# A change to a kernel

A Trainium2 kernel in raw Bass. Each change is traced through the code before it is run; then its result is given, and at the end why.

## The inputs

From the reference program:

~~~python
kernel_name = 'mk_adaln_d2_jaxref_r8_e52c53'
~~~

The reference program's inputs, by name, type and shape:

~~~text
L0_attn_hidden_states: float32 [2, 1024, 256]
L0_attn_W_qkvz: float32 [256, 12288]
L0_attn_W_ba: float32 [256, 64]
L0_attn_conv_w: float32 [8192, 4]
L0_attn_dt_bias: float32 [32]
L0_attn_A_log: float32 [32]
L0_attn_norm_weight: float32 [128]
L0_attn_W_out: float32 [4096, 256]
L0_ffn_W_up: float32 [256, 256]
L0_ffn_W_down: float32 [256, 256]
L0_ffn_W_gate: float32 [8, 256]
L0_ffn_W_expert: float32 [256, 256]
L0_c: float32 [2, 256]
L0_wmod: float32 [256, 1536]
L1_attn_Wq: float32 [256, 256]
L1_attn_bq: float32 [256]
L1_attn_Wk: float32 [256, 64]
L1_attn_bk: float32 [64]
L1_attn_Wv: float32 [256, 64]
L1_attn_bv: float32 [64]
L1_attn_Wo: float32 [256, 256]
L1_attn_bo: float32 [256]
L1_ffn_gate_w: float32 [256, 8]
L1_ffn_w_gate: float32 [8, 256, 176]
L1_ffn_w_up: float32 [8, 256, 176]
L1_ffn_w_down: float32 [8, 176, 256]
L1_c: float32 [2, 256]
L1_wmod: float32 [256, 1536]
~~~

## The kernel

This version passes the check below. Parts that the changes do not touch are left out, as marked.

~~~python
from contextlib import ExitStack
import numpy as np
import concourse.bass as bass
from concourse import mybir
F32 = mybir.dt.float32
BF16 = mybir.dt.bfloat16
I32 = mybir.dt.int32
U32 = mybir.dt.uint32
ALU = mybir.AluOpType
ACT = mybir.ActivationFunctionType
AX = mybir.AxisListType
P = 128
# ... lines 13 to 15 left out
T = 1024
CH = T // P
HK = 16
RATIO = 2
# ... lines 20 to 25 stand in the diff
EPS = 1e-6
def half(x, level, second):
    s = 1 << level
    return x.rearrange("p (q two s) -> p q two s", two=2, s=s)[:, :, int(second), :]
class Shared:
    pass
def wait_apart(eng, sh, s, value):
    eng.wait_ge(s, value)
    eng.sem_inc(sh.apart, 1)
def setup_phase(nc, A, sh, sem):
    with ExitStack() as ctx:
        def sb(name, shape, dt=F32):
            return ctx.enter_context(nc.sbuf_tensor(name, shape, dt))
# ... lines 39 to 46 left out
        loaded, c_e, c_s, c_r, mods, gates_ps, gates_sb, done, sgn = (
            sem(n) for n in ("set_loaded", "set_cexp", "set_csilu", "set_crep", "set_mods", "set_gps",
                             "set_gsb", "set_done", "set_sign"))
        block = ctx.enter_context(nc.Block())
        count = [0]
        @block.sync
        def _(sp):
            loads = [
# ... lines 55 to 66 stand in the diff
            act.activation(c_exp[:], c_t[:].rearrange("p l k b -> p (l k b)"), ACT.Exp, scale=-1.0).then_inc(c_e, 1)
        @block.tensor
        def _(pe):
            pe.wait_ge(loaded, n_loaded)
# ... lines 71 to 124 left out
def ln_phase(nc, A, sh, sem):
    with ExitStack() as ctx:
        def sb(name, shape, dt=F32):
            return ctx.enter_context(nc.sbuf_tensor(name, shape, dt))
# ... lines 129 to 143 left out
        (loaded, st, mv, veps, rs, nm, tr, ht, ba_mm, ba_sb, neg, vec, cum, ex) = (
            sem(n) for n in ("ln_loaded", "ln_st", "ln_mvs", "ln_veps", "ln_rs", "ln_nm", "ln_trs", "ln_ht",
                             "ln_bamm", "ln_basb", "gt_neg", "gt_vec", "gt_cum", "gt_exp"))
        h_out = [sem(f"ln_hout{b}") for b in range(B)]
        ident = sh.masks[:, 0:P]
# ... lines 149 to 161 left out
        def _(dve):
            with dve.Fori(0, CH) as c:
                for b in range(B):
                    n = c * B + b
                    xt = sh.x[:, bass.ds(c, 1), b, :]
# ... lines 167 to 169 left out
                for b in range(B):
                    n = c * B + b
                    xt = sh.x[:, bass.ds(c, 1), b, :]
# ... lines 173 to 198 left out
            for kh in range(HK):
                ins = dve.tensor_tensor(hbr(w1)[:, kh], ba[:, kh, :, :, 1, :].rearrange("p c b r -> p (c b) r"),
# ... lines 201 to 215 left out
            for kh in range(HK):
                ins = dve.scalar_tensor_tensor(hbr(g_flat[:])[:, kh], hbr(w0)[:, kh], -1.0,
# ... lines 218 to 277 left out
def delta_phase(nc, A, sh, sem):
    with ExitStack() as ctx:
        def sb(name, shape, dt=F32):
            return ctx.enter_context(nc.sbuf_tensor(name, shape, dt))
        raw = sb("raw", [P, 4, B, T + 3])
# ... lines 283 to 289 left out
        conv = sb("conv", [P, 4, B, P])
        qkv = [sb(f"qkv{p}", [P, 4, B, P]) for p in range(2)]
# ... lines 292 to 297 left out
        g_below = sb("g_below", [P, M, P])
        decay = sb("decay", [P, M, P])
        kkq = sb("kkq", [P, 2, B, P])
# ... lines 301 to 308 stand in the diff
        k_dec = [sb(f"k_dec{p}", [P, B, RATIO, P]) for p in range(2)]
        v_beta = sb("v_beta", [P, M, P])
        rhs = sb("rhs", [P, M, P])
        u = sb("u", [P, M, P])
        qs = sb("qs", [P, M, P])
# ... lines 314 to 323 left out
        bank = [ctx.enter_context(nc.psum_tensor(f"bank{k}", [P, 512], F32)) for k in range(8)]
        y = sh.y
        ident = sh.masks[:, 0:P]
        below = sh.masks[:, 3 * P + P:5 * P]
        upto = sh.masks[:, 3 * P:4 * P]
        kkq_mask = sh.masks[:, P:3 * P].rearrange("p (a n) -> p a n", a=2)
# ... lines 330 to 347 stand in the diff
            body(1, 1, True, True, True, False)
            with eng.Fori(0, (STEPS - 4) // 2) as j:
# ... lines 350 to 356 left out
        def _(sp):
# ... lines 358 to 370 left out
            def weights(kh, first):
                src = A["L0_attn_W_qkvz"].rearrange("(k p) n -> p k n", p=P)
# ... lines 373 to 375 left out
            def weights_z(kh, first):
                src = A["L0_attn_W_qkvz"].rearrange("(k p) n -> p k n", p=P)
# ... lines 378 to 380 left out
            def weights_out(kh, first):
                src = A["L0_attn_W_out"].rearrange("(h r e) n -> e h r n", e=P, r=RATIO)
# ... lines 383 to 391 left out
            with sp.Fori(1, HK) as kh:
# ... lines 393 to 395 left out
                weights_out(kh, False)
                with sp.Fori(0, CH // 2 - 1) as cc:
# ... lines 398 to 404 stand in the diff
            def project(i, p, ct):
                j = ct // 2
# ... lines 407 to 413 left out
                mm.then_inc(pe_proj, 1)
            def weights_count(i):
# ... lines 416 to 475 stand in the diff
                    pe.wait_ge(ld_const, 16)
                    for ct in range(4):
                        project(0, 0, ct)
                def keys_state():
                    if prev2:
                        pe.wait_ge(dve_s, i - 1)
# ... lines 482 to 487 left out
                    if cur:
                        pe.wait_ge(act_raw, 2 * i + 2)
                    for b in range(B):
                        mm = pe.matmul(bank[1][:, b * 256:(b + 1) * 256], qt(q, b), state[:, b].rearrange("p r e -> p (r e)"),
                                       start=True, stop=True)
                    mm.then_inc(pe_qs, 1)
# ... lines 494 to 501 stand in the diff
                    if not prev:
                        pe.wait_ge(ld_h[p], 16)
                    else:
                        pe.wait_ge(dve_zs, i)
# ... lines 506 to 530 left out
                def turn_decay():
                    pe.wait_ge(act_dec, i + 1)
                    pe.wait_ge(dve_kkq, i + 1)
                    for m in range(M):
                        mm = pe.transpose(bank[5][:, cols(m)], decay[:, m, :], ident)
                    mm.then_inc(pe_dt, 1)
                def turn_m():
                    pe.wait_ge(dve_m, i + 1)
                    if prev:
                        pe.wait_ge(dve_z_l, LATE * (i - 1) + 1)
# ... lines 541 to 553 stand in the diff
                        pe.wait_ge(act_u, i - 1)
                        pe.wait_ge(dve_y, i - 1)
                    elif prev:
                        pe.wait_ge(dve_v, i)
                    for m in range(M):
                        mm = pe.transpose(bank[3][:, cols(m)], qkv[p][:, 2 + m % RATIO, m // RATIO, :], ident)
                    mm.then_inc(pe_v, 1)
                def updates():
                    pe.wait_ge(dve_rhs, i)
                    pe.wait_ge(act_r_l, LATE * i)
                    if cur:
                        pe.wait_ge(dve_v, i + 1)
# ... lines 566 to 572 stand in the diff
                    pe.wait_ge(pl_kd, i)
                    if cur:
                        pe.wait_ge(act_k, i + 1)
                    for m in range(M):
                        mm = pe.matmul(bank[4][:, cols(m)], k_dec[q][:, m // RATIO, m % RATIO, :], u[:, m, :],
# ... lines 578 to 593 left out
                def project_output():
# ... lines 595 to 606 left out
                    mm.then_inc(pe_y, 1)
                def project_next(ct):
                    if ct == 0:
                        pe.wait_ge(*((dve_rhs, i) if prev else (act_raw, 1)))
                    if ct == 2:
                        pe.wait_ge(*((dve_qs, i) if prev else (act_raw, 2)))
# ... lines 613 to 670 stand in the diff
            def raw_copy(i, j):
                act.wait_ge(pe_proj, 4 * i + 2 * j + 2)
                c = i % CH
                for a in range(2):
                    mm = act.activation(raw[:, 2 * j + a, :, bass.ds(c * P + 3, P)],
                                        bank[j][:, a * 256:(a + 1) * 256].rearrange("p (b t) -> p b t", b=B), ACT.Copy)
                mm.then_inc(act_raw, 1)
            def conv_tanh(i, p, j):
# ... lines 679 to 698 stand in the diff
                    for j in range(2):
# ... lines 700 to 705 stand in the diff
                        act.wait_ge(pl_kd, i)
                    act.activation(k_norms[:], bank[4][:, 0:B * P + 2 * B], ACT.Copy).then_inc(act_k, 1)
                    act.wait_ge(pe_dd, i + 1)
                    act.activation(decay[:].rearrange("p m s -> p (m s)"), bank[7][:], ACT.Exp).then_inc(act_dec, 1)
# ... lines 710 to 743 stand in the diff
            def convolve(i, p, j, taps_now):
                c = i % CH
                if 0 in taps_now:
                    dve.wait_ge(act_raw, 2 * i + j + 1)
                    if j == 0:
                        dve.wait_ge(ld_taps[p], 16 * (i // 2 + 1))
                for tap in taps_now:
                    for a in range(2):
                        n = 8 * j + 2 * tap + a
                        src = raw[:, 2 * j + a, :, bass.ds(c * P + tap, P)]
                        dst = conv[:, 2 * j + a]
                        w = taps[p][:, 2 * j + a, tap:tap + 1]
                        if tap == 0:
                            dve.tensor_scalar(dst, src, w, None, ALU.mult).then_inc(dve_conv, 1)
                        else:
                            dve.wait_ge(dve_conv, 16 * i + n - 1)
                            dve.scalar_tensor_tensor(dst, src, w, dst, ALU.mult, ALU.add).then_inc(dve_conv, 1)
            def conv_silu(i, p, j):
                dve.wait_ge(act_conv, 2 * i + j + 1)
                f = lambda t: t[:, 2 * j:2 * j + 2].rearrange("p a b t -> p (a b t)")
                dve.scalar_tensor_tensor(f(qkv[p]), f(qkv[p]), 1.0, f(conv), ALU.add, ALU.mult).then_inc(dve_qkv, 1)
# ... lines 765 to 781 stand in the diff
                    dve.tensor_scalar(norm_w[:], norm_w[:], float(P) ** 0.5, None, ALU.mult)
                    dve.memset(y[:], 0.0).then_inc(dve_init, 1)
                    dve.wait_ge(dve_init, 1)
                    dve.sem_inc(dve_y, 1)
                    for j in range(2):
                        convolve(0, 0, j, range(4))
                    for j in range(2):
                        conv_silu(0, 0, j)
                if prev:
                    dve.wait_ge(pe_ks, i)
                    dve.wait_ge(dve_v, i)
                    for m in range(M):
                        mm = dve.scalar_tensor_tensor(rhs[:, m, :], bank[0][:, cols(m)],
# ... lines 795 to 801 stand in the diff
                    dve.tensor_tensor(qs[:], bank[1][:].rearrange("p (m e) -> p m e", m=M),
                                      qs_scale[q][:].rearrange("p b r -> p (b r)").unsqueeze(2).to_broadcast([P, M, P]),
                                      ALU.mult).then_inc(dve_qs, 1)
                if cur:
                    dve.wait_ge(pe_kkq, i + 1)
                    dve.tensor_tensor(kkq[:], bank[5][:].rearrange("p (a b s) -> p a b s", a=2, b=B),
                                      kkq_mask.unsqueeze(2).to_broadcast([P, 2, B, P]), ALU.mult).then_inc(dve_kkq, 1)
                    dve.wait_ge(act_dec, i + 1)
                    dve.wait_ge(dve_kkq, i + 1)
                    dve.wait_ge(pl_sc, 4 * i + 2)
                    for m in range(M):
# ... lines 813 to 849 stand in the diff
                        b, r = m // RATIO, m % RATIO
                        mm = dve.scalar_tensor_tensor(state[:, b, r, :], state[:, b, r, :], gate[q][:, 5, b, r:r + 1],
# ... lines 852 to 860 stand in the diff
                    for b in range(B):
# ... lines 862 to 873 stand in the diff
        def _(pool):
            def body(i, p, nxt, cur, prev, prev2):
                q = 1 - p
                def below_sums(n, r, first):
                    pool.wait_ge(ld_gate[r], 16 * (n // 2 + 1))
                    if not first:
                        pool.wait_ge(pe_dd, n)
                    pool.tensor_tensor(g_below[:], below.unsqueeze(1).to_broadcast([P, M, P]),
                                       gate[r][:, 1].rearrange("p b r -> p (b r)").unsqueeze(2).to_broadcast([P, M, P]),
                                       ALU.mult).then_inc(pl_g, 1)
                if cur:
                    pool.wait_ge(dve_qkv, 2 * i + 1)
                    if prev:
                        pool.wait_ge(pe_k, i)
# ... lines 888 to 893 stand in the diff
                    pool.tensor_tensor(rnorm[p][:].rearrange("p a b -> p (a b)"), norms,
                                       sh.pw[:, 2:3].to_broadcast([P, 4]), ALU.add).then_inc(pl_rn, 1)
                    pool.wait_ge(pl_rn, 2 * i + 1)
                    pool.tensor_tensor(rnorm[p][:].rearrange("p a b -> p (a b)"), rnorm[p][:].rearrange("p a b -> p (a b)"),
                                       sh.pw[:, 0:1].to_broadcast([P, 4]), ALU.pow).then_inc(pl_rn, 1)
                    pool.wait_ge(pl_rn, 2 * i + 2)
# ... lines 900 to 906 left out
                    pool.tensor_tensor(ks_scale[p][:], gate[p][:, 2], beta_r2[p][:], ALU.mult).then_inc(pl_sc, 1)
                if prev2:
                    pool.wait_ge(dve_o, i - 1)
                    pool.wait_ge(dve_zs, i - 1)
                    if not isinstance(i, int) or i > 2:
                        pool.wait_ge(pl_x, i - 2)
# ... lines 913 to 925 stand in the diff
                    pool.tensor_tensor(o_rnorm[:], o_rnorm[:], sh.pw[:, 0:1].to_broadcast([P, M]), ALU.pow).then_inc(pl_on, 1)
                    pool.wait_ge(pl_on, 2 * i - 2)
                    pool.tensor_tensor(scaled[:], gated[:].rearrange("p (m e) -> p m e", m=M),
                                       o_rnorm[:].unsqueeze(2).to_broadcast([P, M, P]), ALU.mult).then_inc(pl_x, 1)
                if cur:
                    if prev2:
# ... lines 932 to 950 left out
        mm = pe.transpose(bank[:, k * P:(k + 1) * P], sh.normed[w][:, k * P:(k + 1) * P], sh.masks[:, 0:P])
    mm.then_inc(S.turn, 1)
def ln_modulate(dve, sh, w, n, bank, dst, layer, half_of_layer, b, S):
    dve.wait_ge(S.turn, n + 1)
    for k in range(KT):
        ins = dve.tensor_scalar(dst[:, k, :], bank[:, k * P:(k + 1) * P], sh.mod[:, layer, 3 * half_of_layer + 1, k, b:b + 1],
# ... lines 957 to 968 left out
def ffn0_phase(nc, A, sh, sem):
    with ExitStack() as ctx:
        def sb(name, shape, dt=F32):
            return ctx.enter_context(nc.sbuf_tensor(name, shape, dt))
# ... lines 973 to 996 left out
        bank = [[ctx.enter_context(nc.psum_tensor(f"f0_{n}{w}", [P, 512], F32)) for w in range(W)] for n in "ab"]
        neg, loaded, yg, x1, mm_up, relu, mm_down, lg, tops, ex, rt, sh_sb, moe, x2, mm_qkv, qk_sb, v_sb, split, stored, init = (
            sem("f0_" + n) for n in ("neg", "loaded", "yg", "x1", "mm_up", "relu", "mm_down", "lg", "tops", "ex", "rt", "shsb", "moe",
                                     "x2", "mm_qkv", "qk_sb", "v_sb", "split", "stored", "init"))
        SA, SB = LnSems(sem, "f0a"), LnSems(sem, "f0b")
        block = ctx.enter_context(nc.Block())
        tiles = [(w, w // B, w % B) for w in range(W)]
        def xt(c, b, t):
            return t[:, bass.ds(c, 1), b, :].rearrange("p a d -> p (a d)")
        @block.sync
        def _(sp):
# ... lines 1008 to 1013 left out
            for i in range(PARTS):
                for ct in range(3):
                    rows = P if ct < 2 else 64
# ... lines 1017 to 1019 left out
        def _(dve):
# ... lines 1021 to 1027 left out
            with dve.Fori(0, NT // W) as it:
# ... lines 1029 to 1091 left out
                for w, dc, b in tiles:
                    col = bass.ds((it * (W // B) + dc) * P + b * T, P)
                    for k in range(PARTS):
                        if k == 2:
                            dve.wait_ge(split, it * 5 * W + 4 * W + w + 1)
                        ins = dve.tensor_copy(parts[:, k, :, col], qk_hi[k][w][:])
# ... lines 1098 to 1180 left out
def attention_phase(nc, A, sh, sem):
    with ExitStack() as ctx:
        def sb(name, shape, dt=F32):
            return ctx.enter_context(nc.sbuf_tensor(name, shape, dt))
# ... lines 1185 to 1198 left out
        t_ps = ctx.enter_context(nc.psum_tensor("t_ps", [P, 512], F32))
# ... lines 1200 to 1205 left out
        ident = sh.masks[:, 0:P]
# ... lines 1207 to 1424 left out
def ffn1_phase(nc, A, sh, sem, out):
    with ExitStack() as ctx:
        def sb(name, shape, dt=F32):
            return ctx.enter_context(nc.sbuf_tensor(name, shape, dt))
# ... lines 1429 to 1451 left out
        bank = [ctx.enter_context(nc.psum_tensor(f"f1_b{k}", [P, 512], F32)) for k in range(8)]
        loaded, tr, at_sb, mm_o, ob, og, x3, mm_r, lg, tops, idxs, ng, ex, rt, cb, ct_ps, ct_sb = (
            sem("f1_" + n) for n in ("loaded", "tr", "at_sb", "mm_o", "ob", "og", "x3", "mm_r", "lg", "tops", "idxs", "ng", "ex",
                                     "rt", "cb", "ct_ps", "ct_sb"))
        mm_g, mm_u, mm_c, tanh, sl, ccp, prod, hd, mm_y, yg, x4, stored = (
            sem("f1_" + n) for n in ("mm_g", "mm_u", "mm_c", "tanh", "sl", "ccp", "prod", "hd", "mm_y", "yg", "x4", "stored"))
        S = LnSems(sem, "f1")
# ... lines 1459 to 1476 left out
        def _(pe):
            pe.wait_ge(loaded, 128)
            ident = sh.masks[:, 0:P]
# ... lines 1480 to 1572 left out
        def _(dve):
            dve.wait_ge(loaded, 128)
            with dve.Fori(0, ITS) as it:
# ... lines 1576 to 1613 left out
                for w in range(W):
                    for j in range(2):
                        ins = dve.tensor_scalar(comb[:, j, w, :], iota[:], idx_f[:, w, j:j + 1], wt[:, 1 + j, w:w + 1],
# ... lines 1617 to 1640 left out
def build(nc, A, out):
    held = []
    def sem(name):
        held.append(nc.alloc_semaphore(name=name))
        return held[-1]
# ... lines 1646 to 1650 left out
    with ExitStack() as top:
        sh = Shared()
        def sb(name, shape, dt=F32):
            return top.enter_context(nc.sbuf_tensor(name, shape, dt))
        sh.apart = top.enter_context(nc.semaphore("apart"))
        sh.masks = sb("masks_sb", [P, 6 * P])
        sh.mod = sb("mod", [P, 2, 6, KT, B])
        sh.gate = sb("mod_gate", [P, 2, 2, B, DIM])
        sh.pw = sb("pw", [P, 4])
        sh.x = sb("x_res", [P, CH, B, DIM])
# ... lines 1661 to 1667 stand in the diff
            ln_phase(nc, A, sh, sem)
            phase_end()
            delta_phase(nc, A, sh, sem)
            phase_end()
        sh.stats = [sb(f"stats{w}", [P, 6]) for w in range(W)]
        sh.mean_var = [sb(f"mean_var{w}", [P, 2]) for w in range(W)]
        sh.rstd = [sb(f"rstd{w}", [P, 1]) for w in range(W)]
        sh.normed = [sb(f"normed{w}", [P, DIM]) for w in range(W)]
        sh.v_aug = sb("v_aug", [P, NT, NG, 32])
        ffn0_phase(nc, A, sh, sem)
        sh.att = sb("attended", [P, NT, DIM])
        attention_phase(nc, A, sh, sem)
        ffn1_phase(nc, A, sh, sem, out)
def layouts(inp):
# ... lines 1682 to 1691 left out
    rows = lambda m: m.reshape(KT, P, -1).transpose(1, 0, 2)
# ... lines 1693 to 1699 left out
    d["f1_wg"], d["f1_wu"] = (rows(a["L1_ffn_w_" + n].transpose(1, 0, 2).reshape(DIM, E8 * FF)) for n in ("gate", "up"))
    d["f1_wd"] = a["L1_ffn_w_down"].reshape(FT, P, DIM).transpose(1, 0, 2)
    d["f1_expand"] = np.repeat(np.eye(E8, dtype=np.float32), FF, axis=1)
    d["f1_iota"] = np.tile(np.arange(E8, dtype=np.float32), (P, 1))
    i = np.arange(P)
    le = (i[:, None] <= i[None, :]).astype(np.float32)
# ... lines 1706 to 1717 stand in the diff
    from concourse.bass_utils import run_bass_kernel_spmd
    nc = bacc.Bacc("TRN2", target_bir_lowering=False, num_devices=1)
    arrays = {"in_" + name: a for name, a in layouts(inputs).items()}
    A = {name[3:]: nc.dram_tensor(name, a.shape, mybir.dt.from_np(a.dtype), kind="ExternalInput").ap() for name, a in arrays.items()}
    out = nc.dram_tensor("out", (B, T, DIM), F32, kind="ExternalOutput").ap()
    build(nc, A, out)
    return run_bass_kernel_spmd(nc, [arrays], core_ids=[0]).results[0]["out"]
~~~

## The check

Each version is built for the chip and then run in the instruction-level simulator with its race detector on. The run must end, and the outputs must be finite and agree with the reference within bounds. A version can fail by a data race, a semaphore race, a deadlock, NaN or inf, wrong values, a read of memory that it has not written, or a refusal by the build. The simulator fills memory that was never written with NaN and refuses most reads of bytes that still belong to an earlier tile.

## Change 1, to the kernel above

~~~diff
--- before.py
+++ after.py
@@ -20,6 +20,10 @@
 STEPS = HK * CH
 M = B * RATIO
 LEVELS = 7
+SB = 32
+NB = P // SB
+FULL = (0, 5, 6)
+COMPACT = (1, 2, 3, 4)
 WCOL = 768
 QKV = 512
 LN_EPS = 1e-5
@@ -55,12 +59,12 @@
                 (c_t[:, 0], A["c0"]), (c_t[:, 1], A["c1"]),
                 (wmod[:, 0], A["L0_wmod"].rearrange("(k p) n -> p k n", p=P)),
                 (wmod[:, 1], A["L1_wmod"].rearrange("(k p) n -> p k n", p=P)),
-                (sh.masks[:], A["masks"]), (sh.level_masks[:], A["level_masks"]),
+                (sh.masks[:], A["masks"]), (sh.level_masks[:], A["level_masks"]), (sh.block_masks[:], A["block_masks"]),
             ] + [(sh.x[:, :, b], A["L0_attn_hidden_states"][b].rearrange("(c p) d -> p c d", p=P)) for b in range(B)]
             for dst, src in loads:
                 sp.dma_start(dst, src).then_inc(loaded, 16)
                 count[0] += 16
-        n_loaded = 16 * 8
+        n_loaded = 16 * 9
         @block.scalar
         def _(act):
             act.wait_ge(loaded, n_loaded)
@@ -301,8 +305,12 @@
         m_neg = [sb(f"m_neg{p}", [P, M, P]) for p in range(2)]
         a_t = [sb(f"a_t{p}", [P, B, RATIO, P]) for p in range(2)]
         z_neg = [sb(f"z_neg{l}", [P, M * P]) for l in range(LEVELS)]
-        r_inv = [sb(f"r_inv{p}", [P, M * P]) for p in range(2)]
-        t_inv = [sb(f"t_inv{p}", [P, M * P]) for p in range(2)]
+        r_inv = sb("r_inv", [P, M * P])
+        t_inv = sb("t_inv", [P, M * P])
+        m_cmp = sb("m_cmp", [P, P])
+        r_blk = sb("r_blk", [P, M * P])
+        r_cmp = sb("r_cmp", [P, P])
+        t_cmp = sb("t_cmp", [P, P])
         k_norms = sb("k_norms", [P, B * P + 2 * B])
         k_tok = k_norms[:, 0:B * P].rearrange("p (b d) -> p b d", b=B)
         norms = k_norms[:, B * P:]
@@ -330,18 +338,18 @@
         ones = sh.masks[:, 5 * P:5 * P + 1]
         ld_const, ld_wqkv, ld_wz, ld_wout = (sem(n) for n in ("ld_const", "ld_wqkv", "ld_wz", "ld_wout"))
         ld_h, ld_taps, ld_gate = ([sem(f"{n}{p}") for p in range(2)] for n in ("ld_h", "ld_taps", "ld_gate"))
-        (pe_proj, pe_z, pe_kkq, pe_dd, pe_v, pe_k, pe_dt, pe_lev_e, pe_lev_l, pe_inv_e, pe_inv_l, pe_ks, pe_qs, pe_u,
-         pe_s, pe_o, pe_xt, pe_y) = (
-            sem("pe_" + n) for n in ("proj", "z", "kkq", "dd", "v", "k", "dt", "lev_e", "lev_l", "inv_e", "inv_l", "ks",
-                                     "qs", "u", "s", "o", "xt", "y"))
-        act_raw, act_conv, act_dec, act_k, act_t_e, act_t_l, act_r_e, act_r_l, act_u, act_z, act_xt = (
-            sem("act_" + n) for n in ("raw", "conv", "dec", "k", "t_e", "t_l", "r_e", "r_l", "u", "z", "xt"))
-        (dve_conv, dve_qkv, dve_kkq, dve_m, dve_v, dve_a, dve_z_e, dve_z_l, dve_rhs, dve_qs, dve_s, dve_o, dve_zs,
+        (pe_proj, pe_z, pe_kkq, pe_dd, pe_v, pe_k, pe_dt, pe_lev_e, pe_lev_l, pe_inv_e, pe_inv_l, pe_tr, pe_rt, pe_ks, pe_qs,
+         pe_u, pe_s, pe_o, pe_xt, pe_y) = (
+            sem("pe_" + n) for n in ("proj", "z", "kkq", "dd", "v", "k", "dt", "lev_e", "lev_l", "inv_e", "inv_l", "tr", "rt",
+                                     "ks", "qs", "u", "s", "o", "xt", "y"))
+        act_raw, act_conv, act_dec, act_k, act_mc, act_rc, act_rx, act_rt, act_t_l, act_r_l, act_u, act_z, act_xt = (
+            sem("act_" + n) for n in ("raw", "conv", "dec", "k", "mc", "rc", "rx", "rt", "t_l", "r_l", "u", "z", "xt"))
+        (dve_conv, dve_qkv, dve_kkq, dve_m, dve_v, dve_a, dve_z_e, dve_t, dve_z_l, dve_rhs, dve_qs, dve_s, dve_o, dve_zs,
          dve_red, dve_y, dve_init) = (
-            sem("dve_" + n) for n in ("conv", "qkv", "kkq", "m", "v", "a", "z_e", "z_l", "rhs", "qs", "s", "o", "zs",
+            sem("dve_" + n) for n in ("conv", "qkv", "kkq", "m", "v", "a", "z_e", "t", "z_l", "rhs", "qs", "s", "o", "zs",
                                       "red", "y", "init"))
         (pl_sq, pl_rn, pl_sc, pl_g, pl_r, pl_kd, pl_gt, pl_gsq, pl_on, pl_x) = (
-            sem(n) for n in ("pl_sq", "pl_rn", "pl_sc", "pl_g", "pl_r", "pl_kd", "pl_gt", "pl_gsq", "pl_on", "pl_x"))
+            sem("pl_" + n) for n in ("sq", "rn", "sc", "g", "r", "kd", "gt", "gsq", "on", "x"))
         block = ctx.enter_context(nc.Block())
         def turns(eng, body):
             body(0, 0, True, True, False, False)
@@ -398,7 +406,8 @@
                     chunk(kh * CH + cc * 2 + 1, kh, cc * 2 + 1, 1, False)
                     chunk(kh * CH + cc * 2 + 2, kh, cc * 2 + 2, 0, False)
                 chunk(kh * CH + CH - 1, kh, CH - 1, 1, False)
-        EARLY, LATE = 4, LEVELS - 4
+        EARLY, LATE = 5, 2
+        GROWN = len(COMPACT)
         cols = lambda m: slice(m * P, (m + 1) * P)
         @block.tensor
         def _(pe):
@@ -416,60 +425,66 @@
                 return 16 * (i // CH + 1)
             def body(i, p, nxt, cur, prev, prev2):
                 q = 1 - p
-                def level(l, n, done):
-                    src = z_neg[0] if l == 1 else r_inv[n]
+                def level_block(l):
+                    if l == 1:
+                        pe.wait_ge(dve_z_e, EARLY * i + 1)
+                        pe.wait_ge(act_mc, i + 1)
+                    else:
+                        pe.wait_ge(act_rx, GROWN * i + l - 1)
+                    pe.wait_ge(dve_t, GROWN * i + l)
+                    src = z_neg[0] if l == 1 else r_blk
                     for m in range(M):
-                        mm = pe.matmul(bank[6][:, m * 64:(m + 1) * 64], m_neg[n][:, m, :],
+                        mm = pe.matmul(bank[6][SB * m:SB * (m + 1), 0:P], m_cmp[:, SB * m:SB * (m + 1)], src[:, cols(m)], start=True, stop=True)
+                    mm.then_inc(pe_lev_e, 1)
+                def grow_block(l):
+                    pe.wait_ge(dve_t, GROWN * i + l)
+                    pe.wait_ge(dve_z_e, EARLY * i + l + 1)
+                    if l == 1:
+                        pe.wait_ge(*((act_r_l, LATE * i) if prev else (act_dec, i + 1)))
+                    for b in range(NB):
+                        mm = pe.matmul(bank[7][SB * b:SB * (b + 1), 0:P], t_cmp[:, SB * b:SB * (b + 1)],
+                                       z_neg[l][:, b * P:(b + 1) * P], start=True, stop=True)
+                    mm.then_inc(pe_inv_e, 1)
+                def turn_r_blocks(l):
+                    pe.wait_ge(act_rc, GROWN * i + l + 1)
+                    if l == 0 and prev:
+                        pe.wait_ge(dve_z_l, LATE * i)
+                    pe.transpose(bank[6][:, P:2 * P], r_cmp[:], ident).then_inc(pe_tr, 1)
+                def turn_r():
+                    pe.wait_ge(act_rx, GROWN * i)
+                    for m in range(M):
+                        mm = pe.transpose(bank[7][:, cols(m)], r_blk[:, cols(m)], ident)
+                    mm.then_inc(pe_rt, 1)
+                def level_late(l):
+                    if l == 5:
+                        src = r_blk
+                        pe.wait_ge(dve_z_e, EARLY * i)
+                    else:
+                        src = r_inv
+                        pe.wait_ge(act_r_l, LATE * (i - 1) + 1)
+                        pe.wait_ge(pl_r, i)
+                        if cur:
+                            pe.wait_ge(dve_z_e, EARLY * i + 1)
+                    for m in range(M):
+                        mm = pe.matmul(bank[6][:, m * 64:(m + 1) * 64], m_neg[q][:, m, :],
                                        half(src[:, cols(m)], l, True), start=True, stop=True)
-                    mm.then_inc(done, 1)
-                def grow(l, n, done):
+                    mm.then_inc(pe_lev_l, 1)
+                def grow_late(l):
+                    pe.wait_ge(dve_z_l, LATE * (i - 1) + l - EARLY + 1)
+                    if l == 5:
+                        pe.wait_ge(act_rt, i)
+                        if cur:
+                            pe.wait_ge(act_dec, i + 1)
+                    else:
+                        pe.wait_ge(act_t_l, i)
                     for m in range(M):
-                        mm = pe.matmul(bank[7][:, m * 64:(m + 1) * 64], t_inv[n][:, cols(m)],
+                        mm = pe.matmul(bank[7][:, m * 64:(m + 1) * 64], t_inv[:, cols(m)],
                                        half(z_neg[l][:, cols(m)], l, True), start=True, stop=True)
                     if l < LEVELS - 1:
                         for m in range(M):
                             mm = pe.matmul(bank[7][:, 256 + m * 64:256 + (m + 1) * 64], z_neg[l][:, cols(m)],
-                                           half(t_inv[n][:, cols(m)], l, False), start=True, stop=True)
-                    mm.then_inc(done, 1)
-                def level_early(l):
-                    pe.wait_ge(dve_z_e, EARLY * i + l)
-                    if l > 1:
-                        pe.wait_ge(act_r_e, (EARLY - 1) * i + l - 1)
-                    if l == 2:
-                        pe.wait_ge(pl_r, i + 1)
-                    if prev and l < EARLY - 1:
-                        pe.wait_ge(dve_z_l, LATE * (i - 1) + l + 1)
-                    level(l, p, pe_lev_e)
-                def grow_early(l):
-                    pe.wait_ge(act_t_e, EARLY * i + l)
-                    pe.wait_ge(dve_z_e, EARLY * i + l + 1)
-                    if prev and l == 1:
-                        pe.wait_ge(act_t_l, (LATE - 1) * i)
-                    if prev and l == 2:
-                        pe.wait_ge(act_r_l, LATE * i)
-                    grow(l, p, pe_inv_e)
-                def level_late(l):
-                    k = l - EARLY
-                    if k == 0:
-                        pe.wait_ge(act_r_e, (EARLY - 1) * i)
-                        pe.wait_ge(dve_z_e, EARLY * i)
-                    else:
-                        pe.wait_ge(act_r_l, LATE * (i - 1) + k)
-                        if cur:
-                            pe.wait_ge(dve_z_e, EARLY * i + k)
-                    level(l, q, pe_lev_l)
-                def grow_late(l):
-                    k = l - EARLY
-                    pe.wait_ge(dve_z_l, LATE * (i - 1) + k + 1)
-                    if k == 0:
-                        pe.wait_ge(act_t_e, EARLY * i)
-                        if cur:
-                            pe.wait_ge(act_dec, i + 1)
-                    else:
-                        pe.wait_ge(act_t_l, (LATE - 1) * (i - 1) + k)
-                        if cur:
-                            pe.wait_ge(act_t_e, EARLY * i + k)
-                    grow(l, q, pe_inv_l)
+                                           half(t_inv[:, cols(m)], l, False), start=True, stop=True)
+                    mm.then_inc(pe_inv_l, 1)
                 kt = lambda pp, b: qkv[pp][:, 1, b, :]
                 qt = lambda pp, b: qkv[pp][:, 0, b, :]
                 if not prev and not prev2:
@@ -494,8 +509,7 @@
                 def exponents():
                     pe.wait_ge(pl_g, i + 1)
                     if prev:
-                        pe.wait_ge(act_t_e, EARLY * i)
-                        pe.wait_ge(act_r_e, (EARLY - 1) * i)
+                        pe.wait_ge(act_rt, i)
                     pe.matmul(bank[7][:], upto, g_below[:].rearrange("p m s -> p (m s)"), start=True, stop=True).then_inc(pe_dd, 1)
                 def project_z():
                     pe.wait_ge(ld_wz, weights_count(i))
@@ -541,13 +555,6 @@
                     for m in range(M):
                         mm = pe.transpose(bank[6][:, cols(m)], m_neg[p][:, m, :], ident)
                     mm.then_inc(pe_lev_e, 1)
-                def turn_blocks():
-                    pe.wait_ge(dve_z_e, EARLY * i + 1)
-                    if prev:
-                        pe.wait_ge(act_t_l, (LATE - 1) * (i - 1) + 1)
-                    for m in range(M):
-                        mm = pe.transpose(bank[7][:, cols(m)], z_neg[0][:, cols(m)], ident)
-                    mm.then_inc(pe_inv_e, 1)
                 def turn_v():
                     pe.wait_ge(dve_qkv, 2 * i + 2)
                     if prev2:
@@ -566,7 +573,7 @@
                     else:
                         pe.wait_ge(dve_y, i - 1)
                     for m in range(M):
-                        mm = pe.matmul(bank[3][:, cols(m)], r_inv[q][:, cols(m)], rhs[:, m, :], start=True, stop=True)
+                        mm = pe.matmul(bank[3][:, cols(m)], r_inv[:, cols(m)], rhs[:, m, :], start=True, stop=True)
                     mm.then_inc(pe_u, 1)
                 def state_update():
                     pe.wait_ge(act_u, i)
@@ -613,58 +620,60 @@
                     project(i + 1, q, ct)
                 if prev:
                     keys_state()
-                    level_late(4)
+                    turn_r()
+                    level_late(5)
                 if cur:
                     keys_tokens()
                     keys_keys()
                     exponents()
                     project_z()
                 if prev:
-                    grow_late(4)
-                if cur:
+                    grow_late(5)
+                if cur:
+                    turn_m()
                     turn_decay()
-                    turn_m()
                 if nxt:
                     project_next(0)
                 if prev:
-                    level_late(5)
-                if cur:
-                    turn_blocks()
+                    level_late(6)
                 if nxt:
                     project_next(1)
                 if prev:
-                    grow_late(5)
-                if cur:
-                    level_early(1)
+                    grow_late(6)
+                if cur:
+                    turn_r_blocks(0)
+                    turn_v()
+                    level_block(1)
                 if nxt:
                     project_next(2)
                 if prev:
-                    level_late(6)
-                if cur:
-                    grow_early(1)
-                    turn_v()
-                if prev:
-                    grow_late(6)
-                if cur:
-                    level_early(2)
+                    updates()
+                if cur:
+                    grow_block(1)
                 if nxt:
                     project_next(3)
-                if prev:
-                    updates()
-                if cur:
-                    grow_early(2)
+                if cur:
+                    turn_r_blocks(1)
+                    level_block(2)
                 if prev:
                     state_update()
+                if cur:
+                    grow_block(2)
                 if prev2:
                     turn_output()
                 if cur:
-                    level_early(3)
+                    turn_r_blocks(2)
+                    level_block(3)
                 if prev:
                     attend()
+                if cur:
+                    grow_block(3)
                 if prev2:
                     project_output()
                 if cur:
-                    grow_early(3)
+                    turn_r_blocks(3)
+                    level_block(4)
+                    grow_block(4)
             turns(pe, body)
         @block.scalar
         def _(act):
@@ -679,20 +688,30 @@
                 act.wait_ge(dve_conv, 16 * i + 8 * j + 8)
                 act.activation(qkv[p][:, 2 * j:2 * j + 2].rearrange("p a b t -> p (a b t)"),
                                conv[:, 2 * j:2 * j + 2].rearrange("p a b t -> p (a b t)"), ACT.Tanh, scale=0.5).then_inc(act_conv, 1)
-            def inverse(l, n, r_done, t_done):
-                act.activation(half(r_inv[n][:], l, True), bank[7][:, 0:256].rearrange("p (q s) -> p q s", s=1 << l),
-                               ACT.Copy).then_inc(r_done, 1)
-                if l < LEVELS - 1:
-                    act.activation(half(t_inv[n][:], l, False), bank[7][:, 256:512].rearrange("p (q s) -> p q s", s=1 << l),
-                                   ACT.Copy).then_inc(t_done, 1)
             def body(i, p, nxt, cur, prev, prev2):
                 q = 1 - p
-                def early(l):
-                    act.wait_ge(pe_inv_e, EARLY * i + l + 1)
-                    inverse(l, p, act_r_e, act_t_e)
+                def compact(src, dst, done):
+                    for b in range(NB):
+                        rows = slice(SB * b, SB * (b + 1))
+                        whole = src[rows] if len(src.shape) == 3 else src[rows].rearrange("p (m n) -> p m n", m=M)
+                        ins = act.activation(dst[rows].rearrange("p (m c) -> p m c", m=M), whole[:, :, rows], ACT.Copy)
+                    ins.then_inc(done, 1)
+                def grown(l):
+                    act.wait_ge(pe_inv_e, GROWN * i + l)
+                    if l < GROWN:
+                        act.activation(r_cmp[:], bank[7][:, 0:P], ACT.Copy).then_inc(act_rc, 1)
+                    for b in range(NB):
+                        rows = slice(SB * b, SB * (b + 1))
+                        ins = act.activation(r_blk[rows].rearrange("p (m n) -> p m n", m=M)[:, :, rows],
+                                             bank[7][rows, 0:P].rearrange("p (m c) -> p m c", m=M), ACT.Copy)
+                    ins.then_inc(act_rx, 1)
                 def late(l):
                     act.wait_ge(pe_inv_l, LATE * (i - 1) + l - EARLY + 1)
-                    inverse(l, q, act_r_l, act_t_l)
+                    act.activation(half(r_inv[:], l, True), bank[7][:, 0:256].rearrange("p (q s) -> p q s", s=1 << l),
+                                   ACT.Copy).then_inc(act_r_l, 1)
+                    if l < LEVELS - 1:
+                        act.activation(half(t_inv[:], l, False), bank[7][:, 256:512].rearrange("p (q s) -> p q s", s=1 << l),
+                                       ACT.Copy).then_inc(act_t_l, 1)
                 if not prev and not prev2:
                     act.wait_ge(ld_const, 16)
                     act.wait_ge(dve_init, 1)
@@ -700,6 +719,9 @@
                         raw_copy(0, j)
                     conv_tanh(0, 0, 0)
                     conv_tanh(0, 0, 1)
+                if prev:
+                    act.wait_ge(pe_rt, i)
+                    act.activation(t_inv[:], bank[7][:], ACT.Copy).then_inc(act_rt, 1)
                 if cur:
                     act.wait_ge(pe_k, i + 1)
                     if prev:
@@ -710,34 +732,35 @@
                     act.wait_ge(pe_z, i + 1)
                     act.activation(z_tanh[:], bank[2][:], ACT.Tanh, scale=0.5).then_inc(act_z, 1)
                 if prev:
-                    late(4)
-                if cur:
-                    act.wait_ge(pe_inv_e, EARLY * i + 1)
-                    act.activation(t_inv[p][:], bank[7][:], ACT.Copy).then_inc(act_t_e, 1)
+                    late(5)
+                if cur:
+                    act.wait_ge(dve_m, i + 1)
+                    compact(m_neg[p], m_cmp, act_mc)
+                    act.wait_ge(dve_z_e, EARLY * i + 1)
+                    compact(z_neg[0], r_cmp, act_rc)
                 if nxt:
                     raw_copy(i + 1, 0)
                 if prev:
-                    late(5)
-                if cur:
-                    early(1)
-                if prev:
                     late(6)
+                    act.wait_ge(pe_u, i)
+                    act.activation(u[:].rearrange("p m e -> p (m e)"), bank[3][:], ACT.Copy).then_inc(act_u, 1)
+                if cur:
+                    grown(1)
                 if nxt:
                     raw_copy(i + 1, 1)
-                if prev:
-                    act.wait_ge(pe_u, i)
-                    act.activation(u[:].rearrange("p m e -> p (m e)"), bank[3][:], ACT.Copy).then_inc(act_u, 1)
-                if cur:
-                    early(2)
+                if cur:
+                    grown(2)
                 if nxt:
                     conv_tanh(i + 1, q, 0)
                 if prev2:
                     act.wait_ge(pe_xt, i - 1)
                     act.activation(o_t[:].rearrange("p m t -> p (m t)"), bank[2][:], ACT.Copy, scale=norm_w[:]).then_inc(act_xt, 1)
+                if cur:
+                    grown(3)
                 if nxt:
                     conv_tanh(i + 1, q, 1)
                 if cur:
-                    early(3)
+                    grown(4)
             turns(act, body)
         @block.vector
         def _(dve):
@@ -765,17 +788,25 @@
             def join(l, produced, count, done):
                 wait_apart(dve, sh, produced, count)
                 src = half(bank[6][:], 0, True) if l == 0 else bank[6][:, 0:256].rearrange("p (q s) -> p q s", s=1 << l)
-                dve.copy_predicated(half(z_neg[l][:], l, True), sh.level_masks[:, l].rearrange("p (q s) -> p q s", s=1 << l),
+                dve.copy_predicated(half(z_neg[l][:], l, True), sh.level_masks[:, FULL.index(l)].rearrange("p (q s) -> p q s", s=1 << l),
                                     src).then_inc(done, 1)
             def body(i, p, nxt, cur, prev, prev2):
                 q = 1 - p
-                def join_early(l):
-                    join(l, pe_lev_e, EARLY * i + l + 1, dve_z_e)
+                def join_block(l):
+                    wait_apart(dve, sh, pe_lev_e, EARLY * i + l + 1)
+                    dve.copy_predicated(z_neg[l][:].rearrange("p (b m c) -> p b m c", b=NB, m=M),
+                                        sh.block_masks[:, l - 1].rearrange("p (m c) -> p m c", m=M).unsqueeze(1).to_broadcast([P, NB, M, SB]),
+                                        bank[6][:, 0:P].rearrange("p (b c) -> p b c", b=NB).unsqueeze(2).to_broadcast([P, NB, M, SB])
+                                        ).then_inc(dve_z_e, 1)
+                def blocks_t(l):
+                    dve.wait_ge(pe_tr, GROWN * i + l + 1)
+                    dve.tensor_copy(t_cmp[:], bank[6][:, P:2 * P]).then_inc(dve_t, 1)
                 def join_late(l):
                     join(l, pe_lev_l, LATE * (i - 1) + l - EARLY + 1, dve_z_l)
                 if not prev and not prev2:
                     dve.memset(raw[:, :, :, 0:3], 0.0)
                     dve.memset(state[:], 0.0)
+                    dve.memset(r_blk[:], 0.0)
                     for l in range(LEVELS):
                         dve.tensor_copy(z_neg[l][:].rearrange("p (m n) -> p m n", m=M), ident.unsqueeze(1).to_broadcast([P, M, P]))
                     dve.wait_ge(ld_const, 16)
@@ -795,7 +826,7 @@
                                                       ks_scale[q][:, m // RATIO, m % RATIO:m % RATIO + 1], v_beta[:, m, :],
                                                       ALU.mult, ALU.add)
                     mm.then_inc(dve_rhs, 1)
-                    join_late(4)
+                    join_late(5)
                     if prev2:
                         dve.wait_ge(dve_o, i - 1)
                     dve.wait_ge(pe_qs, i)
@@ -813,37 +844,35 @@
                         mm = dve.scalar_tensor_tensor(m_neg[p][:, m, :], decay[:, m, :], beta_r2[p][:, m // RATIO, m % RATIO:m % RATIO + 1],
                                                       kkq[:, 0, m // RATIO, :], ALU.mult, ALU.mult)
                     mm.then_inc(dve_m, 1)
-                    join_early(0)
+                    join(0, pe_lev_e, EARLY * i + 1, dve_z_e)
                     dve.wait_ge(pe_dt, i + 1)
                     dve.tensor_tensor(a_t[p][:], bank[5][:].rearrange("p (b r t) -> p b r t", b=B, r=RATIO),
                                       kkq[:, 1].unsqueeze(2).to_broadcast([P, B, RATIO, P]), ALU.mult).then_inc(dve_a, 1)
-                if prev:
-                    join_late(5)
-                if cur:
                     if prev2:
                         dve.wait_ge(pl_gt, i - 1)
                     dve.wait_ge(act_z, i + 1)
                     dve.scalar_tensor_tensor(z_silu[p][:], z_tanh[:], 1.0, bank[2][:], ALU.add, ALU.mult).then_inc(dve_zs, 1)
-                if nxt:
-                    convolve(i + 1, q, 0, range(2))
-                if cur:
-                    join_early(1)
                 if prev2:
                     dve.wait_ge(pl_gsq, i - 1)
                     dve.tensor_reduce(o_norm[:], gated_sq[:], AX.X, ALU.add).then_inc(dve_red, 1)
                 if prev:
                     join_late(6)
                 if nxt:
-                    convolve(i + 1, q, 0, range(2, 4))
-                if cur:
+                    convolve(i + 1, q, 0, range(2))
+                if cur:
+                    blocks_t(0)
                     dve.wait_ge(pe_v, i + 1)
                     dve.tensor_tensor(v_beta[:], bank[3][:].rearrange("p (m e) -> p m e", m=M),
                                       beta_r[p][:].rearrange("p b r -> p (b r)").unsqueeze(2).to_broadcast([P, M, P]),
                                       ALU.mult).then_inc(dve_v, 1)
-                    join_early(2)
+                    join_block(1)
                 if nxt:
-                    convolve(i + 1, q, 1, range(2))
-                    conv_silu(i + 1, q, 0)
+                    convolve(i + 1, q, 0, range(2, 4))
+                if cur:
+                    blocks_t(1)
+                    join_block(2)
+                if nxt:
+                    convolve(i + 1, q, 1, range(1))
                 if prev:
                     dve.wait_ge(pe_s, i)
                     for m in range(M):
@@ -852,9 +881,13 @@
                                                       bank[4][:, cols(m)], ALU.mult, ALU.add)
                     mm.then_inc(dve_s, 1)
                 if cur:
-                    join_early(3)
+                    blocks_t(2)
                 if nxt:
-                    convolve(i + 1, q, 1, range(2, 4))
+                    conv_silu(i + 1, q, 0)
+                if cur:
+                    join_block(3)
+                if nxt:
+                    convolve(i + 1, q, 1, range(1, 4))
                 if prev:
                     dve.wait_ge(pe_o, i)
                     dve.wait_ge(dve_qs, i)
@@ -862,12 +895,15 @@
                         mm = dve.scalar_tensor_tensor(o[:, b * RATIO:(b + 1) * RATIO, :], bank[5][:, b * 256:(b + 1) * 256].rearrange("p (r e) -> p r e", r=RATIO),
                                                       rnorm[q][:, 0, b:b + 1], qs[:, b * RATIO:(b + 1) * RATIO, :], ALU.mult, ALU.add)
                     mm.then_inc(dve_o, 1)
+                if cur:
+                    blocks_t(3)
+                    join_block(4)
+                if nxt:
+                    conv_silu(i + 1, q, 1)
                 if prev2:
                     dve.wait_ge(pe_y, i - 1)
                     yt = y[:, bass.ds((i - 2) % CH, 1)].rearrange("p c b d -> p (c b d)")
                     dve.tensor_tensor(yt, bank[3][:], yt, ALU.add).then_inc(dve_y, 1)
-                if nxt:
-                    conv_silu(i + 1, q, 1)
             turns(dve, body)
             dve.wait_ge(dve_y, STEPS + 1)
         @block.gpsimd
@@ -888,6 +924,13 @@
                     pool.tensor_tensor(squares[:].rearrange("p a b t -> p (a b t)"), qkv[p][:, 0:2].rearrange("p a b t -> p (a b t)"),
                                        qkv[p][:, 0:2].rearrange("p a b t -> p (a b t)"), ALU.mult).then_inc(pl_sq, 1)
                     below_sums(i, p, not prev)
+                if prev:
+                    pool.wait_ge(act_rx, GROWN * i)
+                    if prev2:
+                        pool.wait_ge(pe_u, i - 1)
+                    pool.tensor_tensor(half(r_inv[:], 5, False), half(r_blk[:], 5, False),
+                                       sh.masks[:, 5 * P:5 * P + SB].unsqueeze(1).to_broadcast([P, 2 * M, SB]), ALU.mult).then_inc(pl_r, 1)
+                if cur:
                     pool.wait_ge(act_k, i + 1)
                     if prev2:
                         pool.wait_ge(dve_o, i - 1)
@@ -913,13 +956,6 @@
                     pool.tensor_tensor(gated[:], o[:].rearrange("p m e -> p (m e)"), z_silu[p][:], ALU.mult).then_inc(pl_gt, 1)
                     pool.wait_ge(pl_gt, i - 1)
                     pool.tensor_tensor(gated_sq[:].rearrange("p m e -> p (m e)"), gated[:], gated[:], ALU.mult).then_inc(pl_gsq, 1)
-                if cur:
-                    pool.wait_ge(dve_z_e, EARLY * i + 1)
-                    if prev2:
-                        pool.wait_ge(pe_u, i - 1)
-                    z0 = half(z_neg[0][:], 1, False)
-                    pool.tensor_tensor(half(r_inv[p][:], 1, False), z0, sh.masks[:, 5 * P:6 * P].unsqueeze(2).to_broadcast([P, P, 2]), ALU.mult).then_inc(pl_r, 1)
-                if prev2:
                     pool.wait_ge(dve_red, i - 1)
                     pool.tensor_tensor(o_rnorm[:], o_norm[:], sh.pw[:, 3:4].to_broadcast([P, M]), ALU.add).then_inc(pl_on, 1)
                     pool.wait_ge(pl_on, 2 * i - 3)
@@ -1661,7 +1697,8 @@
         sh.scratch = nc.dram_tensor("qk_rows", (PARTS, 2 * P + 64, B * T), BF16, kind="Internal").ap()
         sh.y = sb("y_res", [P, CH, B, DIM])
         with ExitStack() as first:
-            sh.level_masks = first.enter_context(nc.sbuf_tensor("level_masks_sb", [P, LEVELS, 256], I32))
+            sh.level_masks = first.enter_context(nc.sbuf_tensor("level_masks_sb", [P, len(FULL), 256], I32))
+            sh.block_masks = first.enter_context(nc.sbuf_tensor("block_masks_sb", [P, len(COMPACT), P], I32))
             setup_phase(nc, A, sh, sem)
             sh.h = first.enter_context(nc.sbuf_tensor("h_res", [P, KT, CH * B * P], F32))
             sh.gates = first.enter_context(nc.sbuf_tensor("gates_sb", [P, STEPS, 6, M], F32))
@@ -1706,12 +1743,17 @@
     sl = (i[:, None] > i[None, :]).astype(np.float32)
     d["masks"] = np.concatenate([np.eye(P, dtype=np.float32), -2 * sl, le * np.float32(P ** -0.5), le, sl,
                                  np.ones((P, P), np.float32)], 1)
-    lm = np.zeros((P, LEVELS, M, 64), np.int32)
-    for l in range(LEVELS):
+    lm = np.zeros((P, len(FULL), M, 64), np.int32)
+    for n, l in enumerate(FULL):
         s = 1 << l
         cols = np.array([c for c in range(P) if (c // s) % 2])
-        lm[:, l] = ((i[:, None] // (2 * s) == cols[None, :] // (2 * s)) & ((i[:, None] // s) % 2 == 0))[:, None, :]
-    d["level_masks"] = lm.reshape(P, LEVELS, 256)
+        lm[:, n] = ((i[:, None] // (2 * s) == cols[None, :] // (2 * s)) & ((i[:, None] // s) % 2 == 0))[:, None, :]
+    d["level_masks"] = lm.reshape(P, len(FULL), 256)
+    bm = np.zeros((P, len(COMPACT), P), np.int32)
+    for n, l in enumerate(COMPACT):
+        s = 1 << l
+        bm[:, n] = ((i[:, None] // (2 * s) == i[None, :] // (2 * s)) & ((i[:, None] // s) % 2 == 0) & ((i[None, :] // s) % 2 == 1))
+    d["block_masks"] = bm
     return {k: np.ascontiguousarray(v) for k, v in d.items()}
 def kernel(**inputs):
     import concourse.bacc as bacc
~~~

### Trace

1. Hunks in order.
- Constants `SB=32`, `NB=4`, `FULL`, `COMPACT`.
- Setup adds one load, `sh.block_masks`, and `n_loaded` becomes 16*9.
- `r_inv` and `t_inv` become single buffers. New buffers are `m_cmp`, `r_blk`, `r_cmp`, `t_cmp`.
- Semaphores: `act_t_e` and `act_r_e` go. `pe_tr`, `pe_rt`, `act_mc`, `act_rc`, `act_rx`, `act_rt`, `dve_t` arrive.
- `EARLY=5`, `LATE=2`, `GROWN=4`.
- PE: levels 1-4 run compactly in banks 6 and 7, levels 5 and 6 late, and the order changes.
- ACT: `compact`, `grown`, `late`, and a `t_inv` copy from bank 7.
- DVE: `join_block`, `blocks_t`, an `r_blk` memset, moved convolutions.
- Pool: the even half of `r_inv` now comes from `r_blk`, and the old copy goes.
- Masks: `level_masks` has three levels, `block_masks` four.

2. Loads: c0, c1, two wmod, masks, level_masks, block_masks and two x make 9, so 144 agrees. `bm` is [128,4,128] int32, matching the tile. Space: two `r_inv` and two `t_inv` took 8192 bytes. The replacements take 3*2048 + 3*512 = 7680. Masks go from 7168 to 3072+2048. Both shrink.

3. Name tuples. PE has 20 names and 20 strings, ACT 13 and 13, DVE 17 and 17, in the same order. Whether left-out lines name a removed semaphore cannot be seen.

4. Counts per chunk.
- `pe_lev_e`: `turn_m` plus four `level_block`, 5. `dve_z_e`: `join(0)` plus four, 5.
- `pe_inv_e` 4. `act_rc`: one compact plus grown(1..3), 4. `pe_tr`, `dve_t` and `act_rx` 4 each.
- `pe_lev_l`, `dve_z_l`, `pe_inv_l` and `act_r_l` 2 each. `act_t_l`, `pl_r`, `pe_rt`, `act_rt` 1.
- At i=0, l=1: `pe_lev_e>=2`, `dve_t>=1`, `act_rx` from 1. At i=127, l=4: `dve_z_e>=640`, the last value. All agree.

5. Is the compact arithmetic right? `m_cmp[32b+k, 32m+c]` holds M_m[32b+k, 32b+c]. `level_block` gives bank 6 row 32m+c, column 32b+n, summed over k against a block-diagonal source. `z_neg[0]` is block diagonal, and `r_blk` is zeroed and then written only on its diagonal blocks. `join_block` views `z_neg[l]` as (b m c) and broadcasts bank 6 over m. The mask's `i // (2*s) == j // (2*s)` with 2s at most 32 keeps only m equal to the row's block. The identity start of `z_neg` fits both layouts. `t_cmp` is `r_cmp` transposed, so `grow_block` yields row 32b+r, column (m c) = R Z, the layout `grown` reads. Correct.

6. Levels 5 and 6. `turn_r` gives the transposed R in bank 7, and ACT copies it to `t_inv`. `half(r_blk,5,True)` feeds level 5. `r_inv` odd 32-column blocks come from `late(5)`, even ones from Pool ([P,8,32] on each operand). Level 6 waits for `act_r_l` 2(i-1)+1 and `pl_r` i. Both halves are written before use.

7. Operand legality. The 32-column outputs start at partitions 0, 32, 64, 96, which the Trainium skill's tensor engine page allows as column tiles. K stays 128. `copy_predicated` has one PSUM input and three free dimensions, like the passing `kkq` broadcast. Its SBUF operands start at partition 0. Pool touches SBUF only.

8. Bank 6, which the Trainium skill's PSUM page guards by bank and quadrant, not by address. `turn_r_blocks(l)` writes P:2P, DVE copies it, and `level_block(l+1)` waits `dve_t` 4i+l+1. `join_block(l)` reads 0:P, and `grow_block(l)` waits `dve_z_e` before the next `turn_r_blocks`. For l=0 the last reader is `join_late(6)`, closed by `dve_z_l>=2i`; at i=0 it is `join(0)`, closed through `act_rc`. `level_late(5)` waits `dve_z_e` 5i; `turn_m` waits `dve_z_l` 2(i-1)+1; `level_late(6)` waits `dve_z_e` 5i+1. No open pair.

9. Bank 7. `grown(l)` reads twice and posts `act_rx` after the second read; `level_block(l+1)` waits on it ahead of `grow_block(l+1)`. `turn_r` waits `act_rx` 4i. `exponents` waits `act_rt` i. `grow_late(5)` waits `act_dec` i+1, `grow_late(6)` waits `act_t_l` i, and `grow_block(1)` waits `act_r_l` 2i. An early `act_rc` only releases a write to bank 6.

10. Could the single `r_inv` be overwritten too soon? Pool waits `pe_u` i-1, and `updates` was its last reader. That `updates` had waited `act_r_l` 2(i-1), so ACT's write of columns 64-95 is also past. ACT's `late(5)` follows its own `pe_u` i-1 wait. `late(6)` meets Pool's columns 64-95, but its `pe_inv_l` follows `level_late(6)`, which waited `pl_r` i. Ordered.

11. The late readers of `r_blk` are `turn_r`, `level_late(5)` and Pool. `grown(1)` comes after ACT's `late(6)`, which implies all three. `t_inv`: the full copy waits `pe_rt` i, later on PE than the last `grow_late(6)`. `t_cmp`: `blocks_t(l)` follows `pe_tr`, later than `grow_block(l)`. `m_cmp` is rewritten after `grown(4)`, and `r_cmp` in `grown(l)` follows `turn_r_blocks(l-1)`. `z_neg[0]` is read by ACT's compact; the next `join(0)` comes through `act_rc`, PE, `pe_lev_e`.

12. First-iteration reads: the `r_blk` memset precedes DVE increments that PE needs for `act_rx`. All four row groups of `m_cmp`, `r_cmp` and bank 7 columns 0:P are written. No unwritten byte is read.

13. Deadlock, middle trip. PE's `updates` now sits before `grow_block(1)` and needs `dve_v` i+1. DVE reaches it after `join_late(6)`, convolve taps 0-1 (raw copy 0, projections 0 and 1, already issued), `blocks_t(0)` and `pe_v`; all PE work precedes. ACT then takes `pe_u` before `grown(1)`. Raw copy 1 follows `grown(1)`, and projection 3 follows `grow_block(1)`, which needs `join_block(1)`. `pe_s` comes before `grow_block(2)`. `conv_silu(0)` needs tanh after `grown(2)`, already supported by `join_block(2)`. `pe_o` precedes `grow_block(3)`, which needs `join_block(3)`, earlier on DVE. Tanh 1 needs convolve 1..3, done before. `grown(4)` needs `join_block(4)`. No cycle.

14. Pool's removed `dve_z_e`/`pe_u` wait and the moved norm chain: is `scaled` safe? `act_rx` 4i implies the prior `turn_output`. In the final body, `dve_o` i-1 implies `attend`, which follows `turn_output`. `z_silu[p]` still waits `pl_gt` i-1, and `join_late(6)` behind `pl_gsq` needs only earlier Pool work. The split convolution keeps `16*i + n - 1`.

15. Weighing: no fault found. The riskiest new access is Pool and ACT sharing the single `r_inv`, closed by `pool.wait_ge(pe_u, i - 1)` and `pe.wait_ge(pl_r, i)`. Residual risk lies in left-out waits. The forecast is a pass.

Verdict before the run: it passes the check (chance of passing: 84 in 100).

### Result

The version failed with a data race.

~~~text
RaceCondition: Single-core race (core 0)
READ(ks_scale0) without proper synchronization with prior op WRITE(ks_scale0) which is Pool instruction #52, but this READ is only synchronized with Pool instructions through #50.
Prior Instruction I-3503 :  PL TensorTensor wait:S[pl_sc]>=3 out=[dt.float32@ks_scale0_set:[[4, 128], [1, 4]]] in=[dt.float32@gate_in0_set+8:[[24, 128], [1, 4]], dt.float32@beta_r20_set:[[4, 128], [1, 4]]] op=AluOpType.mult  update:S[pl_sc]++1
Current Instruction I-2626 : DVE TensorScalarPtr wait:S[dve_v]>=1 out=[dt.float32@rhs_set:[[512, 128], [1, 128]]] in=[dt.float32@bank0_set:[[512, 128], [1, 128]], dt.float32@ks_scale0_set:[[4, 128], [1, 1]], dt.float32@v_beta_set:[[512, 128], [1, 128]]] op0=AluOpType.mult reverse0=False op1=AluOpType.add reverse1=False apply_transpose=False is_tensor_scalar_addr=False is_scalar_tensor_tensor=True is_tensor_tensor_scan=False negate_second_output=False 
~~~

## Trying a fix

The `rhs` loop (I-2626, waiting `dve_v`>=1, so i=1) reads `ks_scale0`, which Pool instruction #52 (I-3503) writes; DVE has followed Pool only through #50. Before `rhs`, DVE waits `pe_ks` and `dve_v`. Its last direct wait on that chunk's scales, `4 * i + 2`, covers two of four `pl_sc` increments; `ks_scale` waits for three and posts the fourth. Formerly `pl_r` was posted after `ks_scale`, and `level_early(2)` waited `pl_r` i+1, so later PE results carried the write to DVE. The change moved `pl_r` ahead of the scales and made it serve `level_late(6)`. A repair must order all four increments before `rhs`: `pl_sc` 4*i does so directly. In the same `prev` body it also covers `qs_scale[q]` and `rnorm[q]`; restoring the old `pl_r` would undo the compact scheme.

~~~diff
--- before.py
+++ after.py
@@ -821,4 +821,5 @@
                 if prev:
                     dve.wait_ge(pe_ks, i)
+                    dve.wait_ge(pl_sc, 4 * i)
                     dve.wait_ge(dve_v, i)
                     for m in range(M):
~~~

Four increments per chunk make 4*i the total after chunk i-1, so `rhs` follows `ks_scale`. Pool reaches that write without any result from DVE's current body, hence no cycle. The next chunk's `pl_sc` increments follow through Pool's queue, and through `act_k` behind `pl_kd` if the left-out lines place that later, as is likely. No space changes. The residual risk is another ordering once carried by `pl_r` or by Pool's removed `dve_z_e` wait. A pass is likely. Chance of passing: 84 in 100.

The patched version passed the check.

The pass confirms that `dve.wait_ge(pl_sc, 4 * i)` cures the fault; the patched version was not run on a chip. It gives up no part of the change. The wait is needed for `rhs` in bodies 1 and 2; later, DVE's waits on `pl_gt` and `pl_gsq` already cover `ks_scale`, so there it is redundant. The forecast's `pl_kd` argument rests on left-out lines, as it says.

## Why change 1 failed

The Trainium skill's overview page gives the rule: the engines run in parallel, and a cross-engine dependency needs a semaphore. A wait on a smaller count leaves the later writes open unless another chain of waits reaches them.

Before the change, the chain ran from Pool's `pl_r` increment through PE's `level_early(2)` to DVE's `join_early(2)`. In bodies 0 and 1, where `prev2` is false, nothing printed replaced it. A chip could read `ks_scale` before Pool had written it, if Pool ran late.

The trace in hindsight. Step 14 named the right place, "Pool's removed `dve_z_e`/`pe_u` wait", but checked only `scaled`, `z_silu[p]` and progress behind `pl_gsq`. It did not ask what the removed block's increment, `.then_inc(pl_r, 1)`, had ordered for other engines. The printed code showed that deletion and the one of PE's `pe.wait_ge(pl_r, i + 1)`. It also showed DVE's only printed `pl_sc` wait, `4 * i + 2`, and the `ks_scale[q]` operand of `rhs`.

Steps 4 and 13 tested counts and progress, which cannot reveal a missing order. Step 15's "no fault found" was therefore false, and it placed the residual risk in left-out waits, although the deciding lines were printed.

To carry over. When a change removes or moves a semaphore increment, or a wait on one, list what the incrementing engine read and wrote before it, and check that each conflicting later access on another engine still follows through some chain of waits.
